# Group-normalised test-time-training scan layer followed by a self-similarity convolution layer

A Trainium2 kernel in raw Bass, and a series of changes to it. Each change is traced through the code, then its result is given.

The kernel works on four images of 256 channels by 1024 positions, held in SBUF as two 128-partition halves. It runs as a series of blocks: group norm, layer norm with projections in eight 512-column blocks, a learning-rate sigmoid, a scan over 64 chunks of 16 tokens, an output projection with residual, and a layer that adds a 5 by 5 local correlation to a convolution. In each block every engine has its own instruction stream, and counted semaphores order them: a producer adds to a semaphore on completion and a consumer waits for the count of its block, chunk or batch. Loops written with `Fori` compute these counts from the loop register, and `value` copies some counts into a register of their own. Buffers such as `R`, `TK`, `XP` and `YB` exist twice and are chosen by the parity of the chunk or batch.

## The inputs

The reference program's inputs, by name, type and shape:

~~~text
x: float32 [4, 256, 32, 32]
L0_conv_ln_w: float32 [256]
L0_conv_ln_b: float32 [256]
L0_conv_q_w: float32 [256, 256]
L0_conv_k_w: float32 [256, 256]
L0_conv_v_w: float32 [256, 256]
L0_conv_o_w: float32 [256, 256]
L0_conv_W1: float32 [8, 32, 32]
L0_conv_b1: float32 [8, 1, 32]
L0_conv_ttt_ln_w: float32 [8, 32]
L0_conv_ttt_ln_b: float32 [8, 32]
L0_conv_lr_w: float32 [8, 1, 256]
L0_conv_lr_b: float32 [8, 1, 1]
L0_conv_tok_idx_delta: float32 [16]
L0_conv_post_w: float32 [256]
L0_conv_post_b: float32 [256]
L1_conv_W: float32 [256, 281]
L1_conv_bias: float32 [256]
~~~

## The kernel

This version passes the check below. Parts that the changes do not touch are left out, as marked.

~~~python
from contextlib import ExitStack
import numpy as np
import concourse.bass as bass
from concourse import mybir
F32 = mybir.dt.float32
ALU = mybir.AluOpType
ACT = mybir.ActivationFunctionType
AX = mybir.AxisListType
ds = bass.ds
P = 128
B, C, H, W_ = 4, 256, 32, 32
N = H * W_
NT = B * N
J = C // P
NH, HD, CS = 8, 32, 16
NC = N // CS
E = 2
BLK = 512
NBLK = NT // BLK
PER = N // BLK
GROUP = 8
KS = 5
S = KS * KS
PAD = KS // 2
RB = 4
NRB = H // RB
RW = RB + 2 * PAD
XW = W_ + 2 * PAD
EPS_GN, EPS_LN, EPS_IN, EPS_NORM = 1e-5, 1e-5, 1e-6, 1e-6
CONST = dict(ident=P, mean_c=P, mean_g=P, chunk_ones=P, emask=E, emask_k=E, causal=E * CS, headmask=NH, inv_t=CS,
             shift_on=7, shift_off=7, spread=8 * P)
PARAM = dict(ln_w=J, ln_b=J, post_w=J, post_b=J, conv_b=J, g=E, bb=E, g_row=HD, b1_row=HD,
             delta=CS, lr_b=1, w1=J * HD)
def columns(widths):
    at, out = 0, {}
    for name, w in widths.items():
        out[name] = (at, w)
        at += w
    return out, at
CONST_AT, NCONST = columns(CONST)
PARAM_AT, NPARAM = columns(PARAM)
def build(nc, x, out, wq, wk, wv, wo, wlr, wx, ws, params, consts, rope):
    ctx = ExitStack()
    with ctx:
        def sb(name, shape):
            return ctx.enter_context(nc.sbuf_tensor(name, shape, F32))
        def sem(name):
            return ctx.enter_context(nc.semaphore(name))
        X = sb("X", [P, J, NT])
        KP = sb("KP", [P, J, NT])
        QP = sb("QP", [P, J, NT])
        KN = sb("KN", [P, J, NT])
        TT = sb("TT", [P, J, NT])
# ... lines 54 to 58 left out
        def pcol(name, i=0, n=1, rows=P):
            at = PARAM_AT[name][0] + i
            return par[0:rows, at:at + n]
        used = [0]
        def scol(n):
            used[0] += n
            assert used[0] <= 512
            return small[:, used[0] - n:used[0]]
        gn_a, gn_c = scol(B * J), scol(B * J)
        eps5, eps6 = scol(1), scol(1)
        neg_g, bbg = scol(E), scol(E)
        g2row = scol(HD)
        amask = scol(E * CS)
        upd_mask = scol(E)
        w0 = scol(J * HD)
        b0 = scol(HD)
        stat = scol(J * B * 2 * 6)
        mv = scol(J * B * 2)
        gm = scol(J * B * 2)
        gdev = scol(J * B)
        tok = scol(CS)
        neg_mean = scol(B)
        counts = []
        def value(eng, v):
            if isinstance(v, int):
                return v
            r = eng.alloc_register(f"count{len(counts)}")
            counts.append(r)
            eng.reg_mov(r, v)
            return eng.snap(r, min_val=1, max_val=1 << 12)
        class Carve:
            def __init__(self):
                self.at = 0
            def __call__(self, *dims):
                n = int(np.prod(dims))
                v = work[:, self.at:self.at + n]
                self.at += n
                assert self.at <= work.shape[1], self.at
                if len(dims) == 1:
                    return v
                names = "abcdef"[:len(dims)]
                return v.rearrange(f"p ({' '.join(names)}) -> p {' '.join(names)}",
                                   **dict(zip(names, dims)))
        PS = ctx.enter_context(nc.psum_tensor("PS", [P, 8, BLK], F32))
        cst = sb("cst", [P, NCONST])
        ones_blk = sb("ones_blk", [P, P])
        def ccol(name, i=0, n=None, rows=P):
            at, w = CONST_AT[name]
            n = w - i if n is None else n
            return cst[0:rows, at + i:at + i + n]
        ident, mean_c, mean_g = ccol("ident"), ccol("mean_c"), ccol("mean_g")
        def group_norm(block, src, tag, extra_vector=None, extra_loads=None):
            s_bn, s_mv, s_g1, s_gc, s_dev, s_g2, s_var, s_sd, s_r, s_a = (
                sem(f"{tag}_{n}") for n in ("bn", "mv", "g1", "gc", "dev", "g2", "var", "sd", "r", "a"))
# ... lines 113 to 116 left out
            def _(sp):
                if extra_loads:
                    extra_loads(sp, s_in, s_par)
# ... lines 120 to 153 left out
            def _(pe):
                if extra_loads:
                    pe.wait_ge(s_par, 32)
                pe.wait_ge(s_mv, B * J)
                nc.tensor.matmul(PS[:, 0, 0:2 * B * J], mean_g, mv, start=True, stop=True).then_inc(s_g1, 1)
                pe.wait_ge(s_dev, 2)
                nc.tensor.matmul(PS[:, 1, 0:B * J], mean_g, gdev, start=True, stop=True).then_inc(s_g2, 1)
            @block.scalar
            def _(act):
                if extra_loads:
                    act.wait_ge(s_k0, 2)
                act.wait_ge(s_var, 1)
                nc.scalar.activation(gn_a, gdev, ACT.Sqrt, bias=eps5).then_inc(s_sd, 1)
        xv = x.rearrange("b (j p) n -> p j b n", p=P)
        s_k0 = sem("s_k0")
        s_w = sem("s_w")
        def first_loads(sp, s_in, s_par):
# ... lines 171 to 174 left out
        with nc.Block() as block:
            s_d = sem("derive")
            def derive(dve, s_par):
# ... lines 178 to 182 left out
                dve.wait_ge(s_par, 32)
                nc.vector.tensor_scalar(neg_g, pcol("g", 0, E), -1.0, None, ALU.mult).then_inc(s_d, 1)
                nc.vector.tensor_tensor(bbg, pcol("bb", 0, E), pcol("g", 0, E), ALU.mult).then_inc(s_d, 1)
                nc.vector.tensor_tensor(g2row, pcol("g_row", 0, HD), pcol("g_row", 0, HD), ALU.mult
                                        ).then_inc(s_d, 1)
                n[0] = 3
                link(nc.vector.tensor_tensor(tok, ccol("inv_t"), pcol("delta", 0, CS), ALU.add))
                link(nc.vector.tensor_scalar(tok, tok, 0.0, None, ALU.max))
                link(nc.vector.tensor_tensor(
                    amask.rearrange("p (e t) -> p e t", e=E),
                    ccol("causal").rearrange("p (e t) -> p e t", e=E),
                    tok.unsqueeze(1).broadcast_to([P, E, CS]), ALU.mult))
                link(nc.vector.tensor_scalar(amask, amask, -1.0, None, ALU.mult))
                link(nc.vector.tensor_scalar(upd_mask, ccol("emask"), tok[:, CS - 1:CS], -1.0,
                                             ALU.mult, ALU.mult))
                link(nc.vector.tensor_scalar(ones_blk[:, :], ccol("chunk_ones"), tok[:, CS - 1:CS], -1.0,
                                             ALU.mult, ALU.mult))
                w1 = pcol("w1", 0, J * HD).rearrange("p (j d) -> p j d", d=HD)
                link(nc.vector.tensor_reduce(gdev[:, 0:J], w1, AX.X, ALU.add))
                link(nc.vector.tensor_reduce(gdev[:, J:J + 1], pcol("b1_row", 0, HD), AX.X, ALU.add))
                link(nc.vector.scalar_tensor_tensor(
                    w0.rearrange("p (j d) -> p j d", d=HD),
                    gdev[:, 0:J].unsqueeze(2).broadcast_to([P, J, HD]), -1.0 / HD, w1, ALU.mult, ALU.add))
                link(nc.vector.scalar_tensor_tensor(
                    b0, gdev[:, J:J + 1].broadcast_to([P, HD]), -1.0 / HD, pcol("b1_row", 0, HD),
                    ALU.mult, ALU.add))
            @block.gpsimd
            def _(pool):
                pool.memset(eps5, EPS_GN).then_inc(s_k0, 1)
                pool.memset(eps6, EPS_IN).then_inc(s_k0, 1)
                pool.memset(neg_mean, -1.0 / HD).then_inc(s_k0, 1)
            group_norm(block, X, "gn1", derive, first_loads)
        carve = Carve()
        cosT, sinT = carve(N), carve(N)
        sq = carve(J, BLK)
        sd = carve(BLK)
        kc, ksw = carve(2, BLK), carve(2, BLK)
        wkv = carve(J, 2 * C)
        wl = carve(J, NH)
        wvw = wsm
        swap = [(i + HD // 2) % HD for i in range(HD)]
        def blk_of(t, i):
            return t[:, ds(i * BLK, BLK)]
        def layer_norm(tag, src, sq, sd, eps, w, b, scale):
            q = {n: sem(f"{tag}_{n}") for n in ("in", "mean", "xc", "sq", "var", "sd", "rs", "xh", "xn")}
            def tile(i, j):
                return src[:, j, ds(i * BLK, BLK)]
            def act_a(act, i):
                for j in range(J):
                    scale(act, i, j).then_inc(q["in"], 1)
# ... lines 233 to 244 left out
            def act_square(act, i, first):
                if not first:
                    act.wait_ge(q["var"], i + 0)
                for j in range(J):
                    act.wait_ge(s_k0, 2)
                    act.wait_ge(q["xc"], i * J + j + 1)
                    nc.scalar.activation(sq[:, j, :], tile(i, j), ACT.Square).then_inc(q["sq"], 1)
# ... lines 252 to 269 left out
            def act_affine(act, i):
                for j in range(J):
                    act.wait_ge(s_k0, 2)
                    act.wait_ge(q["xh"], i * J + j + 1)
                    nc.scalar.activation(tile(i, j), tile(i, j), ACT.Identity, scale=pcol(w, j),
                                         bias=pcol(b, j)).then_inc(q["xn"], 1)
            return q, tile, act_a, pe_mean, dve_center, act_square, pe_var, act_sd, dve_scale, act_affine
        ga8 = sb("ga8", [P, 2, J, NBLK])
        def spread_gn(dve, s):
            for k, src in enumerate((gn_a, gn_c)):
# ... lines 280 to 284 left out
        s_sp = sem("gn_spread")
        with nc.Block() as block:
            q1, xt, act_a, pe_mean, dve_center, act_square, pe_var, act_sd, dve_scale, act_affine = \
                layer_norm("ln1", X, sq, sd, eps5, "ln_w", "ln_b",
                           lambda act, i, j: nc.scalar.activation(
                               X[:, j, ds(i * BLK, BLK)], X[:, j, ds(i * BLK, BLK)], ACT.Identity,
                               scale=ga8[:, 0, j, ds(i, 1)], bias=ga8[:, 1, j, ds(i, 1)]))
            s_proj, s_kc, s_ksw, s_ksin, s_rope, s_tt, s_lr, s_kperm, s_ttf, s_rt = (
                sem(n) for n in ("proj", "kc", "ksw", "ksin", "rope", "tt", "lr", "kperm", "ttf", "ropetab"))
            NPJ = 7
            @block.sync
            def _(sp):
                sp.dma_start(wkv[:, :, 0:C], wk).then_inc(s_w, 16)
                sp.dma_start(wkv[:, :, C:2 * C], wq).then_inc(s_w, 16)
                sp.dma_start(wvw[:, :, :], wv).then_inc(s_w, 16)
                sp.dma_start(wl, wlr).then_inc(s_w, 16)
                sp.dma_start(cosT, rope[:, 0, :]).then_inc(s_rt, 16)
                sp.dma_start(sinT, rope[:, 1, :]).then_inc(s_rt, 16)
                def permute(i, first):
                    if not first:
                        sp.wait_ge(s_kperm, i * 128)
                    sp.wait_ge(s_rope, i * 2 * J + J)
                    for k in range(J):
                        for a2 in range(2):
                            for e in range(E):
                                a = 2 * k + a2
                                r = 2 * HD * a2 + HD * e
                                sp.dma_start(KN[HD * a:HD * a + HD, e, ds(i * BLK, BLK)],
                                             KP[r:r + HD, k, ds(i * BLK, BLK)]).then_inc(s_kperm, 16)
                permute(0, True)
                with sp.Fori(1, NBLK) as i:
                    permute(i, False)
                sp.wait_ge(s_kperm, NBLK * 128)
            @block.tensor
            def _(pe):
                pe.wait_ge(s_w, 64)
                def proj(i, m, first):
                    if m < 2 * J:
                        lhs = lambda j: wkv[:, j, m * P:(m + 1) * P]
                    elif m < 3 * J:
                        lhs = lambda j: wvw[:, j, (m - 2 * J) * P:(m - 2 * J + 1) * P]
                    else:
                        lhs = lambda j: wl[:, j, :]
                    if m == NPJ - 1:
                        first_tile = value(pe, i * (2 * J) + 1)
                        pe.wait_ge(s_w, 64)
                        pe.wait_ge(s_ksw, first_tile)
                        o = PS[0:NH, 2, :]
                    else:
                        o = PS[:, 2 + m, :]
# ... lines 335 to 356 left out
                body(0, True, False)
                with pe.Fori(1, NBLK - 1) as i:
                    body(i, False, False)
                body(NBLK - 1, False, True)
            @block.vector
            def _(dve):
# ... lines 363 to 370 left out
                def finish_target(i):
                    dve.wait_ge(s_kperm, i * 128 + 128)
                    for j in range(J):
                        dve.wait_ge(s_tt, i * J + j + 1)
# ... lines 375 to 392 left out
                body(0, True, False)
                with dve.Fori(1, NBLK - 1) as i:
                    body(i, False, False)
                body(NBLK - 1, False, True)
                finish_target(NBLK - 1)
            @block.gpsimd
            def _(pool):
                def rope_out(i, m):
                    t = m % 2
                    dst = (KP if m < J else QP)[:, m % J, ds(i * BLK, BLK)]
                    h = ds((i % PER) * BLK, BLK)
                    done = value(pool, i * (2 * J) + (m + 1))
                    pool.wait_ge(s_rt, 32)
                    pool.wait_ge(s_ksw, done)
                    nc.gpsimd.tensor_tensor(ksw[:, t, :], ksw[:, t, :], sinT[:, h], ALU.mult).then_inc(s_ksin, 1)
                    pool.wait_ge(s_rt, 32)
                    pool.wait_ge(s_ksin, done)
                    nc.gpsimd.tensor_tensor(dst, ksw[:, t, :], kc[:, t, :], ALU.add).then_inc(s_rope, 1)
                pool.wait_ge(s_rt, 32)
                with pool.Fori(0, NBLK) as i:
                    for m in range(2 * J):
                        rope_out(i, m)
            @block.scalar
            def _(act):
                def v_out(i, j):
                    act.wait_ge(s_proj, i * NPJ + 2 * J + j + 1)
                    nc.scalar.activation(TT[:, j, ds(i * BLK, BLK)], PS[:, 2 + 2 * J + j, :], ACT.Identity,
                                         scale=neg_g[:, j:j + 1], bias=bbg[:, j:j + 1]).then_inc(s_tt, 1)
                def lr_out(i):
                    act.wait_ge(s_proj, i * NPJ + NPJ)
                    nc.scalar.activation(X[0:NH, 0, ds(i * BLK, BLK)], PS[0:NH, 2, :], ACT.Identity,
                                         bias=pcol("lr_b", rows=NH)).then_inc(s_lr, 1)
                def norm(i, first):
                    act_square(act, i, first)
                    act_sd(act, i, first)
                    act_affine(act, i)
                def body(i, last):
                    if not last:
                        norm(i + 1, False)
                    for j in range(J):
                        v_out(i, j)
                    lr_out(i)
                act.wait_ge(s_sp, 2 * J)
                act_a(act, 0)
                act_a(act, 1)
                norm(0, True)
                with act.Fori(0, NBLK - 2) as i:
                    act_a(act, i + 2)
                    body(i, False)
                body(NBLK - 2, False)
                body(NBLK - 1, True)
# ... lines 444 to 449 left out
            def _(act):
                nc.scalar.activation(X[0:NH, 0, :], X[0:NH, 0, :], ACT.Sigmoid).then_inc(s_sig, 1)
            @block.tensor
            def _(pe):
                pe.wait_ge(s_sig, 1)
                for b in range(B):
                    for s in range(8):
                        tr = nc.tensor.transpose(PS[:, 0, (s * B + b) * NH:(s * B + b + 1) * NH],
                                                 X[0:NH, 0, b * N + s * P:b * N + (s + 1) * P],
                                                 ident[0:NH, 0:NH])
                tr.then_inc(s_tr, 1)
                pe.wait_ge(s_cp, 1)
                for n in range(8):
                    if n >= 2:
                        pe.wait_ge(s_mask, n - 1)
                    nc.tensor.matmul(PS[:, 1 + n % 2, 0:256], ccol("spread", n * P, P),
                                     lrt.rearrange("p s b h -> p (s b h)"), start=True, stop=True
                                     ).then_inc(s_spread, 1)
            @block.vector
            def _(dve):
                dve.wait_ge(s_tr, 1)
                nc.vector.tensor_copy(lrt.rearrange("p s b h -> p (s b h)"), PS[:, 0, 0:256]).then_inc(s_cp, 1)
                for n in range(8):
                    dve.wait_ge(s_spread, n + 1)
                    if n:
                        dve.wait_ge(s_lrh, n)
                    nc.vector.tensor_tensor(
                        lrm.rearrange("p (k h) -> p k h", h=NH),
                        PS[:, 1 + n % 2, 0:256].rearrange("p (k h) -> p k h", h=NH),
                        ccol("headmask").unsqueeze(1).broadcast_to([P, 8 * B, NH]), ALU.mult).then_inc(s_mask, 1)
                    dve.wait_ge(s_mask, n + 1)
                    nc.vector.tensor_reduce(
                        lrh.rearrange("p (s n) b -> p s n b", n=8)[:, :, n, :],
                        lrm.rearrange("p (s b h) -> p s b h", b=B, h=NH), AX.X, ALU.add).then_inc(s_lrh, 1)
            @block.sync
            def _(sp):
                sp.wait_ge(s_tr, 1)
                for k in range(J):
                    for a2 in range(2):
                        for e in range(E):
                            a = 2 * k + a2
                            r = 2 * HD * a2 + HD * e
                            sp.dma_start(X[HD * a:HD * a + HD, e, :], QP[r:r + HD, k, :]).then_inc(s_qperm, 16)
# ... lines 493 to 495 left out
        R = [carve(J, B, HD + CS) for _ in range(2)]
        TK = [carve(2, B, E, CS) for _ in range(2)]
        TKH = [carve(2, B, HD) for _ in range(2)]
        KHX = [carve(E, B, HD) for _ in range(2)]
        AM = [carve(B, E, CS) for _ in range(2)]
        Bs = [carve(B, HD) for _ in range(2)]
        Z, SQ, XH, GR = (carve(B, HD) for _ in range(4))
        GL = [carve(B, HD) for _ in range(2)]
        Y = carve(2, B, HD)
        ZQ, SQQ, ZN, ZT = (carve(B, HD) for _ in range(4))
# ... lines 506 to 508 left out
        def bc(v, n=HD):
            return v.unsqueeze(2).broadcast_to([P, v.shape[1], n])
        def grow(v):
            return v.unsqueeze(1).broadcast_to([P, B, HD])
        WB, BB, ZB, QB = 0, 2, (3, 4), (5, 6)
        with nc.Block() as block:
# ... lines 515 to 517 left out
            def chunk(t, c):
                return t.rearrange("p j (b n) -> p (j b) n", b=B)[:, :, ds(c * CS, CS)]
# ... lines 520 to 589 left out
            def _(dve):
# ... lines 591 to 610 left out
                def body(c, p, first, last):
                    T = TKH[p][:, 0, :, :]
# ... lines 613 to 625 left out
                    if not first:
                        dve.wait_ge(q["mx"], c + 0)
                    nc.vector.tensor_reduce(sz, Z, AX.X, ALU.add).then_inc(q["sz"], 1)
                    dve.wait_ge(q["sq"], c + 1)
# ... lines 630 to 662 left out
                body(1, 1, False, False)
                with dve.Fori(1, NC // 2 - 1) as pair:
                    c = pair * 2
                    body(c, 0, False, False)
                    body(c + 1, 1, False, False)
# ... lines 668 to 670 left out
                out_norm(NC - 1, False)
            @block.gpsimd
            def _(pool):
                def prepare(c, p, early):
                    if not early:
                        pool.wait_ge(q["qbase"], c - 1)
                    nc.gpsimd.tensor_tensor(
                        KT2[p], chunk(KP, c).unsqueeze(2).broadcast_to([P, J * B, E, CS]),
                        ccol("emask_k").unsqueeze(1).unsqueeze(3).broadcast_to([P, J * B, E, CS]),
                        ALU.mult).then_inc(q["kt2"], 1)
                    nc.gpsimd.tensor_copy(R[p].rearrange("p k b n -> p (k b) n")[:, :, HD:HD + CS],
                                          chunk(QP, c)).then_inc(q["qr"], 1)
                    if not early:
                        pool.wait_ge(q["tkh"], c - 1)
                    nc.gpsimd.tensor_copy(TK[p][:, 0, :, :, :].rearrange("p b e t -> p e b t"),
                                          TT.rearrange("p e (b n) -> p e b n", b=B)[:, :, :, ds(c * CS, CS)])
                    nc.gpsimd.tensor_copy(TK[p][:, 1, :, :, :].rearrange("p b e t -> p e b t"),
                                          KN.rearrange("p e (b n) -> p e b n", b=B)[:, :, :, ds(c * CS, CS)]
                                          ).then_inc(q["stage"], 1)
                def khx(c, p, early):
                    pool.wait_ge(q["tkh"], c + 1)
                    if not early:
                        pool.wait_ge(q["upd"], c - 1)
                    nc.gpsimd.tensor_tensor(
                        KHX[p], TKH[p][:, 1, :, :].unsqueeze(1).broadcast_to([P, E, B, HD]),
                        upd_mask.unsqueeze(2).unsqueeze(3).broadcast_to([P, E, B, HD]), ALU.mult
                    ).then_inc(q["khx"], 1)
                def body(c, p, first, last, early):
                    khx(c, p, early)
                    pool.wait_ge(q["r"], c + 1)
                    if not first:
                        pool.wait_ge(q["gl"], c + 0)
                    nc.gpsimd.tensor_tensor(rl, sd1, lrh[:, ds(c, 1), :].squeeze(1), ALU.mult
                                            ).then_inc(q["rl"], 1)
                    pool.wait_ge(q["sz"], c + 1)
                    nc.gpsimd.tensor_tensor(mx, sz, sd1, ALU.mult).then_inc(q["mx"], 1)
                    pool.wait_ge(q["mx"], c + 1)
                    nc.gpsimd.tensor_tensor(mx, mx, neg_mean, ALU.mult).then_inc(q["mx2"], 1)
                    pool.wait_ge(q["mx2"], c + 1)
                    pool.wait_ge(q["m"], c + 1)
                    nc.gpsimd.tensor_tensor(mcor, mx, m12[:, 1, :], ALU.mult).then_inc(q["mc"], 1)
                    pool.wait_ge(q["mc"], c + 1)
                    nc.gpsimd.tensor_tensor(m12[:, 0, :], mcor, m12[:, 0, :], ALU.add).then_inc(q["mcor"], 1)
                    if not first:
                        pool.wait_ge(q["zq"], c + 0)
                        nc.gpsimd.tensor_tensor(SQQ, ZQ, ZQ, ALU.mult).then_inc(q["sqq"], 1)
                    if not last:
                        prepare(c + 2, p, False)
                prepare(0, 0, True)
                prepare(1, 1, True)
                body(0, 0, True, False, True)
                body(1, 1, False, False, True)
                with pool.Fori(1, NC // 2 - 1) as pair:
                    c = pair * 2
                    body(c, 0, False, False, False)
                    body(c + 1, 1, False, False, False)
                body(NC - 2, 0, False, True, False)
                body(NC - 1, 1, False, True, False)
                pool.wait_ge(q["zq"], NC)
                nc.gpsimd.tensor_tensor(SQQ, ZQ, ZQ, ALU.mult).then_inc(q["sqq"], 1)
            @block.scalar
            def _(act):
# ... lines 733 to 746 left out
                def out_sd(c):
                    act.wait_ge(q["ssq"], c + 1)
                    nc.scalar.activation(sdq, ssq, ACT.Sqrt, bias=eps6, scale=1.0 / HD).then_inc(q["sdq"], 1)
# ... lines 750 to 774 left out
                body(1, 1, False, False)
                with act.Fori(1, NC // 2 - 1) as pair:
                    c = pair * 2
                    body(c, 0, False, False)
                    body(c + 1, 1, False, False)
# ... lines 780 to 784 left out
            def _(sp):
                sp.wait_ge(s_qperm, 16 * 2 * J * E)
        carve = Carve()
        sq, sd = carve(J, BLK), carve(BLK)
        with nc.Block() as block:
            s_pre, s_wo, s_o, s_x1 = (sem(n) for n in ("pre", "wo", "o", "x1"))
            s_xr = [sem(f"xr{b}") for b in range(B)]
# ... lines 792 to 798 left out
            def _(sp):
                sp.dma_start(wsm[:, :, :], wo).then_inc(s_wo, 16)
                for b in range(B):
                    sp.dma_start(KN[:, :, b * N:(b + 1) * N], xv[:, :, b, :]).then_inc(s_xr[b], 16)
            @block.tensor
            def _(pe):
                pe.wait_ge(s_wo, 16)
                def body(i, first, last):
                    pe.wait_ge(q2["xn"], i * J + J)
                    if not last:
                        pe_mean(pe, i + 1, False)
                    for m in range(J):
                        if m == J - 1 and not last:
                            pe_var(pe, i + 1, False)
                        if not first:
                            pe.wait_ge(s_x1, (i - 1) * J + m + 1)
                        for j in range(J):
                            mm = nc.tensor.matmul(PS[:, 2 + m, :], wsm[:, j, m * P:(m + 1) * P], ot(i, j),
                                                  start=(j == 0), stop=(j == J - 1))
                        mm.then_inc(s_o, 1)
                pe_mean(pe, 0, True)
                pe_var(pe, 0, True)
                body(0, True, False)
                with pe.Fori(1, NBLK - 1) as i:
                    body(i, False, False)
                body(NBLK - 1, False, True)
            @block.vector
            def _(dve):
                def pre(i):
                    for j in range(J):
                        nc.vector.scalar_tensor_tensor(blk_of(TT[:, j, :], i), blk_of(TT[:, j, :], i),
                                                       pcol("g", j), blk_of(X[:, j, :], i),
                                                       ALU.mult, ALU.add).then_inc(s_pre, 1)
                def residual(i):
                    for m in range(J):
                        dve.wait_ge(s_o, i * J + m + 1)
                        nc.vector.tensor_tensor(blk_of(KN[:, m, :], i), PS[:, 2 + m, :],
                                                blk_of(KN[:, m, :], i), ALU.add).then_inc(s_x1, 1)
                for b in range(B):
                    dve.wait_ge(s_xr[b], 16)
                pre(0)
                pre(1)
                dve_center(dve, 0)
                dve_scale(dve, 0)
                with dve.Fori(0, NBLK - 2) as i:
                    pre(i + 2)
                    dve_center(dve, i + 1)
                    dve_scale(dve, i + 1)
                    residual(i)
                dve_center(dve, NBLK - 1)
                dve_scale(dve, NBLK - 1)
                residual(NBLK - 2)
                residual(NBLK - 1)
            @block.scalar
            def _(act):
                def norm(i, first):
                    act_square(act, i, first)
                    act_sd(act, i, first)
                    act_affine(act, i)
                act_a(act, 0)
                act_a(act, 1)
                norm(0, True)
                with act.Fori(0, NBLK - 2) as i:
                    act_a(act, i + 2)
                    norm(i + 1, False)
                norm(NBLK - 1, False)
# ... lines 865 to 867 left out
        NXP = J * XW * W_
        XP = [flat(KP)[:, s * NXP:(s + 1) * NXP].rearrange("p (j r x) -> p j r x", j=J, x=W_)
              for s in range(2)]
        NG = NRB * RW * XW
        G = flat(QP)[:, 0:NG]
        STAGES = [(NRB, RW * XW, 2 * XW, (RW - 2) * XW), (NRB, (RW - 2) * XW, XW, KS * XW),
# ... lines 874 to 876 left out
        DST, SRC = [], [G.rearrange("p (r w) -> p r w", w=RW * XW)]
# ... lines 878 to 886 left out
        TMP = [flat(X)[:, k * 2048:k * 2048 + r * kept].rearrange("p (r w) -> p r w", w=kept)
               for k, (r, w, _, kept) in zip((0, 1, 2, 0, 1, 2, 0), STAGES)]
        YB = [flat(TT)[:, 4096 + s * 2048:4096 + (s + 1) * 2048].rearrange("p (k n) -> p k n", k=PER * J)
              for s in range(2)]
        DN = carve(NRB, S)
        DSQ = carve(NRB, S)
        nrm = carve(NRB)
        DT = carve(N)
        wsw = carve(C)
        ov = out.rearrange("b (j p) n -> p j b n", p=P)
        with nc.Block() as block:
            (s_w2, s_pad, s_xg, s_gram, s_gs, s_tmp, s_st, s_dsq, s_dss, s_dsd, s_dr, s_dn, s_dt, s_dtc,
             s_conv, s_relu, s_y) = (
                sem(n) for n in ("w2", "pad", "xg", "gram", "gs", "btmp", "bstage", "dsq", "dss", "dsd", "dr",
                                 "dn", "dt", "dtc", "conv", "relu", "yfin"))
            s_out = [sem(f"out{s}") for s in range(2)]
            NS = len(STAGES)
            CV = PER * J
            @block.sync
            def _(sp):
                sp.dma_start(wsm[:, :, :], wx).then_inc(s_w2, 16)
                sp.dma_start(wsw[0:S, :], ws).then_inc(s_w2, 16)
                def store(b, p, h):
                    sp.wait_ge(s_y, b * CV + (h + 1) * J)
                    for o in range(J):
                        sp.dma_start(ov[:, o, ds(b, 1), h * BLK:(h + 1) * BLK].rearrange("p b n -> p (b n)"),
                                     YB[p][:, h * J + o, :]).then_inc(s_out[p], 16)
                with sp.Fori(0, B // 2) as pair:
                    b = pair * 2
                    for p in range(2):
                        for h in range(PER):
                            store(b + p, p, h)
                for p in range(2):
                    sp.wait_ge(s_out[p], 16 * CV * B // 2)
            @block.gpsimd
            def _(pool):
                for p in range(2):
                    nc.gpsimd.memset(XP[p][:, :, 0:PAD, :], 0.0)
                    nc.gpsimd.memset(XP[p][:, :, XW - PAD:XW, :], 0.0)
                g3 = G.rearrange("p (r x) -> p r x", x=XW)
                nc.gpsimd.memset(g3[:, :, 0:PAD], 0.0)
                nc.gpsimd.memset(g3[:, :, XW - PAD:XW], 0.0).then_inc(s_pad, 1)
                def fin(b, p, k):
                    h, o = divmod(k, J)
                    pool.wait_ge(s_relu, b * CV + k + 1)
                    nc.gpsimd.tensor_tensor(YB[p][:, k, :], YB[p][:, k, :],
                                            KN[:, o, ds(b * N + h * BLK, BLK)], ALU.add).then_inc(s_y, 1)
                with pool.Fori(0, B // 2) as pair:
                    b = pair * 2
                    for p in range(2):
                        for k in range(CV):
                            fin(b + p, p, k)
            @block.tensor
            def _(pe):
                pe.wait_ge(s_w2, 32)
                pe.wait_ge(s_pad, 1)
                def gram(b, p, first):
                    pe.wait_ge(s_xg, b * J + J)
                    for rb in range(NRB):
                        if not (first and rb < 4):
                            pe.wait_ge(s_gs, b * NRB + rb - 3)
                        for j in range(J):
                            mm = nc.tensor.matmul(
                                PS[:, rb % 4, 0:RW * W_],
                                XP[p][:, j, PAD + RB * rb:PAD + RB * rb + RB, :].rearrange("p r x -> p (r x)"),
                                XP[p][:, j, RB * rb:RB * rb + RW, :].rearrange("p r x -> p (r x)"),
                                start=(j == 0), stop=(j == J - 1))
                        mm.then_inc(s_gram, 1)
                def conv(b, p, first):
                    pe.wait_ge(s_dn, b + 1)
                    if not first:
                        pe.wait_ge(s_dtc, b * 2)
                    for rb in range(NRB):
                        tr = nc.tensor.transpose(PS[0:S, 4 + rb // 4, (rb % 4) * P:(rb % 4 + 1) * P],
                                                 DN[:, rb, :], ident)
                    tr.then_inc(s_dt, 1)
                    pe.wait_ge(s_dtc, b * 2 + 2)
                    for k in range(CV):
                        h, o = divmod(k, J)
                        if not (first and k < 2):
                            pe.wait_ge(s_relu, b * CV + k - 1)
                        bank = 6 + k % 2
                        for j in range(J):
                            nc.tensor.matmul(PS[:, bank, :], wsm[:, j, o * P:(o + 1) * P],
                                             XP[p][:, j, PAD + 16 * h:PAD + 16 * h + 16, :].rearrange(
                                                 "p r x -> p (r x)"), start=(j == 0), stop=False)
                        nc.tensor.matmul(PS[:, bank, :], wsw[0:S, o * P:(o + 1) * P],
                                         DT[0:S, h * BLK:(h + 1) * BLK], start=False, stop=True
                                         ).then_inc(s_conv, 1)
                gram(0, 0, True)
                gram(1, 1, False)
                conv(0, 0, True)
                for b in range(2, B):
                    gram(b, b % 2, False)
                    conv(b - 1, (b - 1) % 2, False)
                conv(B - 1, 1, False)
            @block.vector
            def _(dve):
                def body(b, first):
                    for k, (r, w, sh, kept) in enumerate(STAGES):
                        dve.wait_ge(s_tmp, b * NS + k + 1)
                        nc.vector.scalar_tensor_tensor(DST[k], SRC[k][:, :, 0:kept], ccol("shift_off", k, 1),
                                                       TMP[k], ALU.mult, ALU.add).then_inc(s_st, 1)
                    dve.wait_ge(s_st, b * NS + NS)
                    D = DST[-1].rearrange("p (a r) w -> p a (r w)", r=KS)
                    nc.vector.tensor_tensor(DSQ, D, D, ALU.mult).then_inc(s_dsq, 1)
                    dve.wait_ge(s_dsq, b + 1)
                    nc.vector.tensor_reduce(nrm, DSQ, AX.X, ALU.add).then_inc(s_dss, 1)
                    dve.wait_ge(s_dsd, b + 1)
                    nc.vector.reciprocal(nrm, nrm).then_inc(s_dr, 1)
                    dve.wait_ge(s_dr, b + 1)
                    if not first:
                        dve.wait_ge(s_dt, b + 0)
                    nc.vector.tensor_tensor(DN, D, nrm.unsqueeze(2).broadcast_to([P, NRB, S]), ALU.mult
                                            ).then_inc(s_dn, 1)
                body(0, True)
                with dve.Fori(1, B) as b:
                    body(b, False)
            @block.scalar
            def _(act):
                def scale(b, p, first):
                    if not first:
                        act.wait_ge(s_conv, (b - 1) * CV)
                    for j in range(J):
                        nc.scalar.activation(
# ... lines 1012 to 1024 left out
                    for k, (r, w, sh, kept) in enumerate(STAGES):
                        if k == 0:
                            act.wait_ge(s_gs, b * NRB + NRB)
                        else:
                            act.wait_ge(s_st, b * NS + k)
                        nc.scalar.activation(TMP[k], SRC[k][:, :, sh:sh + kept], ACT.Copy,
                                             scale=ccol("shift_on", k, 1)).then_inc(s_tmp, 1)
                    act.wait_ge(s_dss, b + 1)
                    nc.scalar.activation(nrm, nrm, ACT.Sqrt, bias=eps6).then_inc(s_dsd, 1)
                def dt_copy(b, first):
                    act.wait_ge(s_dt, b + 1)
                    if not first:
                        act.wait_ge(s_conv, b * CV)
                    for h in range(2):
                        nc.scalar.activation(DT[0:S, h * BLK:(h + 1) * BLK], PS[0:S, 4 + h, :], ACT.Copy
                                             ).then_inc(s_dtc, 1)
                def relu(b, p, first):
                    if not first:
                        act.wait_ge(s_out[p], (b - p) * (CV * 8))
                    for k in range(CV):
                        h, o = divmod(k, J)
                        act.wait_ge(s_conv, b * CV + k + 1)
                        nc.scalar.activation(YB[p][:, k, :], PS[:, 6 + k % 2, :], ACT.Relu,
                                             bias=pcol("conv_b", o)).then_inc(s_relu, 1)
                scale(0, 0, True)
                evacuate(0, True)
                scale(1, 1, True)
                stages(0)
                evacuate(1, False)
                dt_copy(0, True)
                relu(0, 0, True)
                for b in range(2, B):
                    scale(b, b % 2, False)
                    stages(b - 1)
                    evacuate(b, False)
                    dt_copy(b - 1, False)
                    relu(b - 1, (b - 1) % 2, b == 2)
# ... lines 1062 to 1064 left out
def constants():
# ... lines 1066 to 1069 left out
    c["mean_c"] = np.full((P, P), 1.0 / C)
    c["mean_g"] = (p[:, None] // GROUP == p[None, :] // GROUP) / GROUP
    c["chunk_ones"] = p[:, None] // CS == p[None, :] // CS
    c["emask"] = row_e[:, None] == np.arange(E)
    c["emask_k"] = ((p // HD) % E)[:, None] == np.arange(E)
    col_e, col_t = np.divmod(np.arange(E * CS), CS)
    c["causal"] = (row_e[:, None] == col_e) & (row_t[:, None] <= col_t)
    c["headmask"] = (row_head[:, None] == np.arange(NH)) / HD
    c["inv_t"] = np.broadcast_to((1.0 / np.arange(1, CS + 1, dtype=np.float32)), (P, CS))
    r, xx = np.divmod(p, W_)
    bits = np.stack([(r >> 1) & 1, r & 1] + [(xx >> k) & 1 for k in (4, 3, 2, 1, 0)], 1)
    c["shift_on"], c["shift_off"] = bits, 1 - bits
    c["spread"] = np.concatenate([p[:, None] == n * CS + row_t[None, :] for n in range(8)], 1)
    table = np.concatenate([np.asarray(c[k], np.float32).reshape(P, w) for k, w in CONST.items()], 1)
    inv = (1.0 / 10000.0 ** (np.arange(0, HD, 2, dtype=np.float32) / np.float32(HD))).astype(np.float32)
    angle = np.arange(N, dtype=np.float32)[None, :] * inv[:, None]
    cos, sin = np.cos(angle), np.sin(angle)
    rope = np.stack([np.tile(np.concatenate([cos, cos]), (P // HD, 1)),
                     np.tile(np.concatenate([-sin, sin]), (P // HD, 1))], 1)
    return np.ascontiguousarray(table), np.ascontiguousarray(rope.astype(np.float32))
def kernel(x, L0_conv_ln_w, L0_conv_ln_b, L0_conv_q_w, L0_conv_k_w, L0_conv_v_w, L0_conv_o_w, L0_conv_W1,
           L0_conv_b1, L0_conv_ttt_ln_w, L0_conv_ttt_ln_b, L0_conv_lr_w, L0_conv_lr_b,
           L0_conv_tok_idx_delta, L0_conv_post_w, L0_conv_post_b, L1_conv_W, L1_conv_bias):
    import concourse.bacc as bacc
    from concourse.bass_utils import run_bass_kernel_spmd
    a = np.asarray
    paired = [4 * e + 2 * k + a2 for k in range(J) for a2 in range(2) for e in range(E)]
    rows = [4 * e + g for g in range(4) for e in range(E)]
    def stationary(w):
        return np.ascontiguousarray(a(w).T.reshape(J, P, -1).transpose(1, 0, 2))
    def by_head(w):
        return a(w).reshape(NH, HD, C)[paired].reshape(C, C)
    def channels(v):
        return a(v).reshape(J, P).T
    pars = dict(
        ln_w=channels(L0_conv_ln_w), ln_b=channels(L0_conv_ln_b), post_w=channels(L0_conv_post_w),
# ... lines 1106 to 1109 left out
        delta=np.tile(a(L0_conv_tok_idx_delta)[None], (P, 1)),
        lr_b=np.tile(a(L0_conv_lr_b).reshape(NH, 1), (P // NH, 1)),
# ... lines 1112 to 1124 left out
    aps = {k: nc.dram_tensor(f"in_{k}", arrays[k].shape, F32, kind="ExternalInput").ap() for k in order}
    o = nc.dram_tensor("out_0", (B, C, N), F32, kind="ExternalOutput").ap()
# ... lines 1127 to 1131 left out
~~~

## The check

Each version is built for the chip and then run in the instruction-level simulator with its race detector on. The run must end, and the outputs must be finite and agree with the reference within bounds. A version can fail by a data race (a PSUM bank conflict among them), a semaphore race, a deadlock, NaN or inf, wrong values, a read of memory that it has not written, or a refusal by the build. The simulator fills memory that was never written with NaN and refuses most reads of bytes that still belong to an earlier tile.

## Change 1, to the kernel above

~~~diff
--- before.py
+++ after.py
@@ -705,7 +705,7 @@
                     pool.wait_ge(q["sz"], c + 1)
                     nc.gpsimd.tensor_tensor(mx, sz, sd1, ALU.mult).then_inc(q["mx"], 1)
                     pool.wait_ge(q["mx"], c + 1)
-                    nc.gpsimd.tensor_tensor(mx, mx, neg_mean, ALU.mult).then_inc(q["mx2"], 1)
+                    nc.gpsimd.tensor_scalar(mx, mx, -1.0 / HD, None, ALU.mult).then_inc(q["mx2"], 1)
                     pool.wait_ge(q["mx2"], c + 1)
                     pool.wait_ge(q["m"], c + 1)
                     nc.gpsimd.tensor_tensor(mcor, mx, m12[:, 1, :], ALU.mult).then_inc(q["mc"], 1)
~~~

The change multiplies mx by the immediate -1.0 / HD with a GpSimd tensor_scalar, where a tensor_tensor with neg_mean did so before. Two things are to be checked: whether the new instruction leaves in mx the same product that mcor is built from, and whether q["mx"] and q["mx2"] still order the write of mx, its in-place scaling and the read for mcor.

`neg_mean = scol(B)` is four columns of `small`, and `pool.memset(neg_mean, -1.0 / HD)` fills each with -1/32. The old multiply therefore scaled every element of `mx` by -0.03125. The new `tensor_scalar` takes that number as an immediate, with the same source, destination and operation. The factor is minus a power of two, so fp32 holds it exactly in either form, and `mcor` is built from the same product.

The multiply of `sz` by `sd1` raises `q["mx"]` once per chunk, and `pool.wait_ge(q["mx"], c + 1)` holds the scaling until that write has completed. The scaling still carries `.then_inc(q["mx2"], 1)`, and `pool.wait_ge(q["mx2"], c + 1)` holds the multiply into `mcor`. Each semaphore rises once in each of the 64 chunks, and chunk c waits for c + 1. The next chunk rewrites `mx` only after `pool.wait_ge(q["mc"], c + 1)`, which the multiply that read `mx` satisfies.

The memset of `neg_mean` stays, so `s_k0` reaches 3 against printed waits for 2.

Verdict: it passes the check.

Result: the version passed the check.

## Change 2, to the kernel above

~~~diff
--- before.py
+++ after.py
@@ -976,9 +976,12 @@
                 gram(0, 0, True)
                 gram(1, 1, False)
                 conv(0, 0, True)
-                for b in range(2, B):
-                    gram(b, b % 2, False)
-                    conv(b - 1, (b - 1) % 2, False)
+                with pe.Fori(1, B // 2) as pair:
+                    b = pair * 2
+                    gram(b, 0, False)
+                    conv(b - 1, 1, False)
+                    gram(b + 1, 1, False)
+                    conv(b, 0, False)
                 conv(B - 1, 1, False)
             @block.vector
             def _(dve):
@@ -1040,7 +1043,7 @@
                                              ).then_inc(s_dtc, 1)
                 def relu(b, p, first):
                     if not first:
-                        act.wait_ge(s_out[p], (b - p) * (CV * 8))
+                        act.wait_ge(s_out[p], b * (CV * 8))
                     for k in range(CV):
                         h, o = divmod(k, J)
                         act.wait_ge(s_conv, b * CV + k + 1)
~~~

The change turns the TensorE loop over gram and conv into a pe.Fori over pairs of batches and makes relu wait on s_out[p] for b * (CV * 8). Two things are to be checked: whether the loop issues gram and conv in the order and with the counts the other engines expect, and whether relu's count on s_out[p] matches the earlier stores from YB[p] for each p.

B // 2 is 2, so `pe.Fori(1, B // 2)` makes one trip with b = 2: `gram` of batch 2, `conv` of 1, `gram` of 3, `conv` of 2. The Python loop issued the same four calls in the same order, with the same parities and `first` false. The counts, such as `b * J + J` on `s_xg`, come out equal, so TensorE's side holds.

One batch is stored by `store` with PER * J = 4 DMAs of 16, so it adds 64 to `s_out[p]`. For batch 2, `b * (CV * 8)` is 64, which batch 0 supplies. Batch 3 uses `YB[1]` after batch 1, and its count becomes 3 * 32 = 96. Only batch 1 has been stored from `YB[1]`, so `s_out[1]` is 64.

The missing 32 must come from batch 3's own stores. SP waits there for `s_y` to reach 12 + 2 = 14, and three finished batches give 12. GpSimd's `fin` for batch 3 waits for `s_relu` at 13, and it is 12. Only ScalarE's parked `relu` raises it, so the circle is closed: a deadlock.

Verdict: it deadlocks.

Result: the version deadlocked.

~~~text
DeadlockException: Deadlock detected!
simulate(): machine quiescent with 29 timeline(s) still parked — deadlock:
  Core 0: ACT waits for SP, SP waits for PL, PL waits for ACT.
  The program has branches, so an instruction said to be still to come may never run.
  Core 0: ACT is stuck at I-3045 (EventSemaphore, just before kernel.py:1050): out1 (Sem237) is 64 and must be >= 96. SP I-2451 (DMACopy, kernel.py:912) adds 16 on each pass of its loop, and SP is stuck in that loop at I-3154; 3 more instructions would add to it.
  Core 0: SP is stuck at I-3154 (FusedRegOps, just before kernel.py:912): yfin (Sem235) is 12 and must be >= 14. PL I-2494 (TensorTensor, kernel.py:932) adds 1 on each pass of its loop, and PL is stuck in that loop at I-3164; 7 more instructions would add to it.
[cut]
~~~

## Change 3, on top of change 1

~~~diff
--- before.py
+++ after.py
@@ -77,7 +77,6 @@
         gm = scol(J * B * 2)
         gdev = scol(J * B)
         tok = scol(CS)
-        neg_mean = scol(B)
         counts = []
         def value(eng, v):
             if isinstance(v, int):
@@ -210,7 +209,6 @@
             def _(pool):
                 pool.memset(eps5, EPS_GN).then_inc(s_k0, 1)
                 pool.memset(eps6, EPS_IN).then_inc(s_k0, 1)
-                pool.memset(neg_mean, -1.0 / HD).then_inc(s_k0, 1)
             group_norm(block, X, "gn1", derive, first_loads)
         carve = Carve()
         cosT, sinT = carve(N), carve(N)
@@ -300,9 +298,8 @@
                 sp.dma_start(wl, wlr).then_inc(s_w, 16)
                 sp.dma_start(cosT, rope[:, 0, :]).then_inc(s_rt, 16)
                 sp.dma_start(sinT, rope[:, 1, :]).then_inc(s_rt, 16)
-                def permute(i, first):
-                    if not first:
-                        sp.wait_ge(s_kperm, i * 128)
+                def permute(i):
+                    sp.wait_ge(s_kperm, i * 128)
                     sp.wait_ge(s_rope, i * 2 * J + J)
                     for k in range(J):
                         for a2 in range(2):
@@ -311,9 +308,8 @@
                                 r = 2 * HD * a2 + HD * e
                                 sp.dma_start(KN[HD * a:HD * a + HD, e, ds(i * BLK, BLK)],
                                              KP[r:r + HD, k, ds(i * BLK, BLK)]).then_inc(s_kperm, 16)
-                permute(0, True)
-                with sp.Fori(1, NBLK) as i:
-                    permute(i, False)
+                with sp.Fori(0, NBLK) as i:
+                    permute(i)
                 sp.wait_ge(s_kperm, NBLK * 128)
             @block.tensor
             def _(pe):
~~~

The change deletes neg_mean and its memset, and runs every permute, block 0 included, in one sp.Fori with a wait on s_kperm. Two things are to be checked: whether the wait on s_kperm for i * 128 is valid and can be met in every iteration from 0, and whether every wait on s_k0 is met by the two increments from eps5 and eps6.

One `permute` issues J * 2 * E = 8 DMAs with `.then_inc(s_kperm, 16)`, so each block adds 128. In iteration 0 the wait is for 0, which a semaphore that starts at 0 and only rises meets at once. The number goes to `sp.wait_ge` directly, not through `value` with its declared minimum of 1. Iteration i waits for i * 128, exactly the sum of the i blocks that SP has already issued. Block i starts only when those have landed, so the `i * 128 + 128` that `finish_target` waits for needs all eight DMAs of block i. By the Trainium skill's page on DMA, the full increment of 16 means that all data has landed. The wait on `s_rope` keeps its expression, which is 2 for block 0.

The memsets of `eps5` and `eps6` each add 1 to `s_k0`, which ends at 2. The printed waits in `group_norm`, `act_square` and `act_affine` ask for 2 and are met. The version it starts from scales `mx` by the immediate `-1.0 / HD`, so no printed line reads `neg_mean`.

Verdict: it passes the check.

Result: the version passed the check.

## Change 4, on top of change 3

~~~diff
--- before.py
+++ after.py
@@ -77,6 +77,7 @@
         gm = scol(J * B * 2)
         gdev = scol(J * B)
         tok = scol(CS)
+        neg_mean = scol(B)
         counts = []
         def value(eng, v):
             if isinstance(v, int):
@@ -209,6 +210,7 @@
             def _(pool):
                 pool.memset(eps5, EPS_GN).then_inc(s_k0, 1)
                 pool.memset(eps6, EPS_IN).then_inc(s_k0, 1)
+                pool.memset(neg_mean, -1.0 / HD).then_inc(s_k0, 1)
             group_norm(block, X, "gn1", derive, first_loads)
         carve = Carve()
         cosT, sinT = carve(N), carve(N)
@@ -701,7 +703,7 @@
                     pool.wait_ge(q["sz"], c + 1)
                     nc.gpsimd.tensor_tensor(mx, sz, sd1, ALU.mult).then_inc(q["mx"], 1)
                     pool.wait_ge(q["mx"], c + 1)
-                    nc.gpsimd.tensor_scalar(mx, mx, -1.0 / HD, None, ALU.mult).then_inc(q["mx2"], 1)
+                    nc.gpsimd.tensor_tensor(mx, mx, neg_mean, ALU.mult).then_inc(q["mx2"], 1)
                     pool.wait_ge(q["mx2"], c + 1)
                     pool.wait_ge(q["m"], c + 1)
                     nc.gpsimd.tensor_tensor(mcor, mx, m12[:, 1, :], ALU.mult).then_inc(q["mc"], 1)
~~~

The change brings back neg_mean with its memset and multiplies mx by it in a tensor_tensor instead of by an immediate. Two things are to be checked: whether neg_mean has the shape of mx and is written before the GpSimd body reads it, and whether a wait for 2 on s_k0 guarantees eps5 and eps6 are written when three memsets increment it.

`neg_mean = scol(B)` gives 128 partitions by 4 columns. `sz` is the reduction of `Z`, carved as (B, HD), over its last axis, so it and `mx` are 128 by 4 as well, and the `tensor_tensor` is elementwise. The memset stands in an earlier GpSimd stream than the scan. Right before the read, `pool.wait_ge(q["mx"], c + 1)` waits for a GpSimd multiply that was issued after the memset. The Trainium skill's GPSIMD page says that an instruction completes when all eight cores are done, and its TensorE page says that each core is strict FIFO. That completion therefore implies the memset's, and each element holds -1/32, the factor that the immediate had.

`s_k0` now receives three increments, from `eps5`, `eps6` and `neg_mean` in this order. No core finishes a later memset before an earlier one, so the completed memsets are always the first ones in that list. A count of 2 thus means `eps5` and `eps6` at least. Of the printed `act.wait_ge(s_k0, 2)` lines, the one in `group_norm` stands before a read of `eps5`, and no printed ScalarE instruction reads `neg_mean`.

Verdict: it passes the check.

Result: the version passed the check.
